# A change to a kernel

A Trainium2 kernel in Tile for eight cores. Each change is traced through the code before it is run; then its result is given, and at the end why.

## The inputs

From the reference program:

~~~python
kernel_name = 'mk_vit_tower_postln_d1_tok_img512_r4_fbab72'
~~~

The reference program's inputs, by name, type and shape, before any split over the cores:

~~~text
x: bfloat16 [64, 84, 84, 3]
L0_tok_conv_w: bfloat16 [16, 16, 15, 128]
L0_tok_conv_b: bfloat16 [128]
L0_tok_gamma: bfloat16 [128]
L0_tok_beta: bfloat16 [128]
L0_tok_dense_w: bfloat16 [128, 128]
L0_tok_dense_b: bfloat16 [128]
L0_attn_K1_w: bfloat16 [128, 128]
L0_attn_K1_b: bfloat16 [128]
L0_attn_Q1_w: bfloat16 [128, 128]
L0_attn_K2_w: bfloat16 [128, 128]
L0_attn_K2_b: bfloat16 [128]
L0_attn_Q2_w: bfloat16 [128, 128]
L0_attn_V_w: bfloat16 [128, 128]
L0_attn_lambda_q1: bfloat16 [8, 1]
L0_attn_lambda_k1: bfloat16 [8, 1]
L0_attn_lambda_q2: bfloat16 [8, 1]
L0_attn_lambda_k2: bfloat16 [8, 1]
L0_attn_gn_w: bfloat16 [128]
L0_attn_gn_b: bfloat16 [128]
L0_attn_out_w: bfloat16 [128, 128]
L0_attn_out_b: bfloat16 [128]
L0_ffn_gfc1_w: bfloat16 [128, 128]
L0_ffn_gfc1_b: bfloat16 [128]
L0_ffn_gfc2_w: bfloat16 [8, 128]
L0_ffn_gfc2_b: bfloat16 [8]
L0_ffn_W1: bfloat16 [512, 128]
L0_ffn_b1: bfloat16 [512]
L0_ffn_W2: bfloat16 [128, 512]
L0_ffn_b2: bfloat16 [128]
L0_ffn_ln_g: bfloat16 [128]
L0_ffn_ln_b: bfloat16 [128]
L0_ffn_tv_W1: bfloat16 [8, 512, 128]
L0_ffn_tv_b1: bfloat16 [8, 512]
L0_ffn_tv_W2: bfloat16 [8, 128, 512]
L0_ffn_tv_b2: bfloat16 [8, 128]
L0_ffn_tv_ln_g: bfloat16 [8, 128]
L0_ffn_tv_ln_b: bfloat16 [8, 128]
~~~

## The kernel

This version passes the check below. Parts that the changes do not touch are left out, as marked.

~~~python
import contextlib
import concourse.bass as bass
from concourse import mybir
from concourse.libnrt import PhysicalAddress
from concourse.replica_groups import logical_to_physical_core_id
from concourse.kernels.custom_comms.operand import get_peer_info
BF = mybir.dt.bfloat16
F32 = mybir.dt.float32
ACT = mybir.ActivationFunctionType
ALU = mybir.AluOpType
AX = mybir.AxisListType
def input_shard_spec():
    c8 = ("core_a", "core_b", "hbm")
    return {"x": (c8, None, None, None), "L0_ffn_tv_W1": (c8, None, None), "L0_ffn_tv_W2": (c8, None, None)}
def _t(h):
    return h[tuple(slice(None) for _ in h.shape)]
def _d(h, offset, dims):
    return bass.AP(_t(h).tensor, offset, [list(d) for d in dims])
def kernel(tc, ins, outs):
    nc = tc.nc
    I = lambda n: ins[n]
    out = outs[0]
    with tc.sbuf_pool(name="sb", bufs=1) as sb, tc.psum_pool(name="ps", bufs=1) as ps:
        ncnt = [0]
        def S(shape, dt, name):
            return sb.tile(shape, dt, name=name)
        def PB(bank, shape, dt, name):
            ncnt[0] += 1
            return ps.tile(shape, dt, name=f"{name}_{ncnt[0]}", offset=2048 * bank)
        def after(*ins):
            es = contextlib.ExitStack()
            for i in ins:
                es.enter_context(tc.issue_after(i.ins))
            return es
        nc.scalar.preload_act_table_set("natural_log_exp_and_others")
        xt = S([40, 5 + 18 * 252], BF, "xt")
        onesq = S([128, 512], BF, "onesq")
# ... lines 38 to 50 left out
        SL = {2: 0, 3: 1, 4: 2, 0: 3}
# ... lines 52 to 57 left out
        ident = S([128, 128], BF, "ident")
        nc.gpsimd.memset(ident[:], 1.0)
        nc.gpsimd.affine_select(out=ident[:], in_=ident[:], compare_op=ALU.is_equal, fill=0.0, base=0,
                                pattern=[[-1, 128]], channel_multiplier=1)
        PBASE = 56
        pm = S([128, 336], BF, "pm")
        nc.vector.memset(pm[:], 0.0)
        nc.vector.tensor_copy(
            pm[:, PBASE:PBASE + 144].rearrange("p (a b) -> p a b", a=8)[:, :, 0:16],
            ident[:].rearrange("p (a b) -> p a b", a=8),
        )
        zt = S([128, 8, 32], BF, "zt")
        qt = S([128, 2, 8, 32], BF, "qt")
        vbd = S([128, 8, 2, 4, 16], BF, "vbd")
        nc.vector.memset(zt[:], 0.0)
        nc.vector.memset(qt[:], 0.0)
        nc.vector.memset(vbd[:], 0.0)
        zer = S([128, 128], BF, "zer")
        nc.vector.memset(zer[:], 0.0)
        cbc = S([128, 1], BF, "cbc")
        nc.gpsimd.dma_start(out=cbc[:], in_=_d(I("L0_tok_conv_b"), 0, [[1, 128], [1, 1]]))
        vec = S([8, 128], BF, "vec")
        for i, n in enumerate(["L0_tok_dense_b", "L0_attn_out_b", "L0_tok_conv_b", "L0_tok_gamma", "L0_tok_beta",
                               "L0_attn_gn_w", "L0_attn_gn_b", "L0_ffn_gfc1_b"]):
            nc.gpsimd.dma_start(out=vec[i:i + 1, :], in_=_d(I(n), 0, [[128, 1], [1, 128]]))
        wn = S([128, 8, 128], BF, "wn")
        wnames = ["L0_attn_Q1_w", "L0_attn_Q2_w", "L0_attn_K1_w", "L0_attn_K2_w", "L0_attn_V_w", "L0_attn_out_w", "L0_ffn_gfc1_w"]
        dw = S([128, 128], BF, "dw")
        nc.sync.dma_start(out=dw[:], in_=_t(I("L0_tok_dense_w")))
        for i, n in enumerate(wnames):
            nc.sync.dma_start(out=wn[:, i, :], in_=_t(I(n)))
        nc.sync.dma_start(out=wn[0:8, 7, :], in_=_t(I("L0_ffn_gfc2_w")))
        w1n = S([128, 2, 4, 128], BF, "w1n")
        w2n = S([128, 2, 512], BF, "w2n")
        nc.sync.dma_start(out=w1n[:, 0, :, :], in_=_d(I("L0_ffn_tv_W1"), 0, [[512, 128], [1, 512]]))
        nc.sync.dma_start(out=w2n[:, 0, :], in_=_d(I("L0_ffn_tv_W2"), 0, [[512, 128], [1, 512]]))
        nc.sync.dma_start(out=w1n[:, 1, :, :], in_=_d(I("L0_ffn_W1"), 0, [[512, 128], [1, 512]]))
        nc.sync.dma_start(out=w2n[:, 1, :], in_=_t(I("L0_ffn_W2")))
        cen = S([128, 128], BF, "cen")
        nc.gpsimd.tensor_scalar_add(cen[:], ident[:], -1.0 / 128.0)
        lamr = S([1, 4, 8], BF, "lamr")
        for i, n in enumerate(["L0_attn_lambda_q1", "L0_attn_lambda_q2", "L0_attn_lambda_k1", "L0_attn_lambda_k2"]):
# ... lines 100 to 103 left out
        nc.gpsimd.dma_start(out=gb2c[:], in_=_d(I("L0_ffn_gfc2_b"), 0, [[1, 8], [1, 1]]))
        lmul = S([1, 2, 8], F32, "lmul")
        nc.gpsimd.tensor_mul(lmul[:], lamr[:, 0:2, :], lamr[:, 2:4, :])
        sel = S([16, 4, 128], BF, "sel")
        nc.gpsimd.memset(sel[:], 0.0)
        nc.gpsimd.tensor_scalar_mul(sel[:].rearrange("r g (a k) -> r g a k", a=4)[:, :, :, 0:25],
                                    bass.AP(ident[:].tensor, 0, [[ident[:].ap[0][0], 16], [1, 4], [4, 4], [0, 25]]), -1.0)
        tvb1 = S([128, 512], BF, "tvb1")
        tvb2 = S([9, 128], BF, "tvb2")
# ... lines 113 to 124 left out
        onef = S([1, 128], F32, "onef")
        xb = xt[:].ap[0][0]
        nc.vector.tensor_copy(xq[:], bass.AP(xt[:].tensor, 2 + 48, [[xb, 40], [252, 18], [1, 54]]))
        for j in (0, 3, 4, 2):
            d_ = xqc[:, SL[j], 0:972].rearrange("p (c r x) -> p c r x", c=3, r=18)
            s_ = bass.AP(xt[:].tensor, 2 + 48 * j, [[xb, 40], [1, 3], [252, 18], [3, 18]])
            if j == 0:
                nc.vector.tensor_copy(d_, s_)
                dv_p = nc.vector.memset(d_[:, :, :, 0:1], 0.0)
            elif j == 2:
                with after(dv_p):
                    nc.vector.tensor_copy(d_[:, 0:2], bass.AP(s_.tensor, s_.offset, [[xb, 40], [1, 2], [252, 18], [3, 18]]))
                nc.scalar.activation(d_[:, 2], bass.AP(s_.tensor, s_.offset + 2, [[xb, 40], [252, 18], [3, 18]]), ACT.Copy)
            else:
                nc.scalar.activation(d_, s_, ACT.Copy)
        nc.vector.memset(tvb1[:], 0.0)
        nc.vector.memset(tvb2c[:], 0.0)
# ... lines 142 to 149 left out
        def xtr(j, t):
            g, c = divmod(t, 3)
            r, n = R0[g] + 1, GR[g]
            m = 18 * n
            if j == 1:
                src = bass.AP(xq[:].tensor, r * 54 + c, [[xq[:].ap[0][0], 40], [3, m]])
            else:
                m = 128
                k = c * 324 + r * 18
                src = xqc[:, SL[j], k:k + 128]
            bk, tt = (0, t) if t < 5 else (1, t - 5)
            return nc.tensor.transpose(xp[0:m, bk, tt * 200 + j * 40:tt * 200 + j * 40 + 40], src, ident[0:40, 0:40])
        SH = [(0, 0), (0, -1), (0, 1), (-1, 0), (1, 0)]
        fp = [PB(4 + g, [128, 384], F32, "fp") for g in range(3)]
        we = [S([128, 384], BF, f"we{g}") for g in range(3)]
        M = [128, 128, 72]
        P0 = [0, 8, 5]
        WS = [wc[:, 0], wc[:, 1], wb[:]]
        pe_x = []
        def fold(g, i0, i1):
            k = 96 if g == 2 else 128
            for i in range(i0, i1):
                a, b = SH[i]
                off = PBASE + (R0[g] - P0[g] - a) * 18 - 1 - b
                pe_x[:] = [nc.tensor.matmul(fp[g][0:M[g], :], pm[0:k, off:off + M[g]], WS[g][:, i, :], start=(i == 0), stop=(i == 4))]
# ... lines 175 to 179 left out
        dv_xk = nc.vector.tensor_copy(xka[0:126, 0:5, :], xp[0:126, 0, 0:1000].rearrange("p (t c) -> p t c", t=5))
        nc.scalar.activation(xkb[0:126, 0:1, :], xp[0:126, 1, 0:200].rearrange("p (t c) -> p t c", t=1), ACT.Copy)
        nc.scalar.activation(xkb[0:72, 1:4, :], xp[0:72, 1, 200:800].rearrange("p (t c) -> p t c", t=3), ACT.Copy)
        with after(dv_xk):
            nc.vector.memset(mrow[:], 0.0)
# ... lines 185 to 193 left out
        for g in range(3):
            with after(*pe_x):
                fold(g, 0, 5)
            if g == 1:
                dv_w1 = nc.vector.tensor_copy(we[g][0:M[g]], fp[g][0:M[g]])
            else:
                nc.scalar.activation(we[g][0:M[g]], fp[g][0:M[g]], ACT.Copy)
        with after(dv_w1):
            nc.vector.memset(gx[:], 1.0)
            for i, (ce, cb) in enumerate([(0.030029296875, 0.76171875), (0.03 - 0.030029296875, 0.76 - 0.76171875)]):
                nc.vector.memset(coef[:, i], ce)
            nc.vector.memset(onef[:], 1.0)
        pq = []
        def P(f, *a, **k):
            with after(*pq):
                pq[:] = [f(*a, **k)]
            return pq[0]
        MM, TR = nc.tensor.matmul, nc.tensor.transpose
        cp = PB(3, [128, 512], F32, "cp")
        yp = PB(7, [128, 200], F32, "yp")
        wp = PB(2, [128, 8, 128], BF, "wp")
        wpk = PB(1, [128, 2, 128], BF, "wpk")
        wqk = S([128, 2, 8, 2, 16], BF, "wqk")
        def wqk_copy(u):
            nc.vector.tensor_copy(wqk[:, u].rearrange("p h m d -> p m h d"), (wp, wpk)[u][:, 0:2, :].rearrange("p m (h d) -> p m h d", h=8))
        for t in range(9):
            g, c = divmod(t, 3)
            K = 18 * GR[g]
            xk = xka[0:K, t, :] if t < 5 else xkb[0:K, t - 5, :]
            P(MM, yp[:], we[g][0:K, c * 128:c * 128 + 128], xk, start=(t == 0), stop=(t == 8))
            if t == 5:
                for i in range(2):
                    P(TR, wp[:, i, :], wn[:, i, :], ident[:])
                wqk_copy(0)
        yb = S([128, 8, 25], BF, "yb")
        ypv = yp[:].rearrange("p (j i b) -> p b i j", j=5, i=5)
        ybv = yb[:].rearrange("p b (i j) -> p b i j", i=5)
        dv_y = nc.vector.tensor_add(ybv, ypv, bass.AP(cbc[:].tensor, 0, [[cbc[:].ap[0][0], 128], [0, 8], [0, 5], [0, 5]]))
        P(MM, cp[:, 272:280], vec[:], ident[0:8, 0:8], start=True, stop=True)
        colb = S([128, 8], BF, "colb")
        ac_c = nc.scalar.activation(colb[:], cp[:, 272:280], ACT.Copy)
        cf = S([128, 8], F32, "cf")
        with after(dv_y):
            dv_z = nc.vector.tensor_copy(cf[:], cp[:, 272:280])
        dwp = PB(0, [128, 128], BF, "dwp")
        P(TR, dwp[:], dw[:], ident[:])
        for i in range(2):
            P(TR, wpk[:, i, :], wn[:, 2 + i, :], ident[:])
        with after(dv_z):
            wqk_copy(1)
        dwT = S([128, 128], BF, "dwT")
        with after(ac_c):
            ac_c = nc.scalar.activation(dwT[:], dwp[:], ACT.Copy)
        P(MM, cp[:, 290:291], dw[:], colb[:, 4:5], start=True, stop=True)
        yc = PB(4, [128, 200], F32, "yc")
        P(MM, yc[:], cen[:], yb[:].rearrange("p b s -> p (b s)"), start=True, stop=True)
        zb = S([128, 1], F32, "zb")
        nc.vector.tensor_add(zb[:], cp[:, 290:291], cf[:, 0:1])
        zbb = S([128, 1], BF, "zbb")
        dv_z = nc.vector.tensor_copy(zbb[:], zb[:])
        sq = S([128, 200], BF, "sq")
        with after(ac_c):
            ac_s = nc.scalar.activation(sq[:], yc[:], ACT.Square)
        wcp = PB(1, [128, 512], F32, "wcp")
        P(MM, wcp[:], dwT[:], wqk[:].rearrange("p u h m d -> p (u h m d)"), start=True, stop=True)
        wcq = S([128, 2, 2, 128], BF, "wcq")
        dv_q = []
        for u in range(2):
            with after(dv_z, *dv_q):
                dv_q.append(nc.vector.tensor_scalar_mul(wcq[:, u].rearrange("p g d -> p (g d)"), wcp[:, 256 * u:256 * u + 256], cf[:, 3:4]))
        vp = PB(5, [128, 200], F32, "vp")
        P(MM, vp[:], onesq[:, 0:128], sq[:], start=True, stop=True)
        wd = S([128, 128], BF, "wd")
        with after(ac_s):
            nc.scalar.activation(wd[:], dw[:], ACT.Copy, scale=cf[:, 3:4])
        rs1 = S([128, 200], F32, "rs1")
        nc.scalar.activation(rs1[:], vp[:], ACT.Ln, bias=1e-3, scale=1.0 / 128.0)
        w_ = wqk[:].rearrange("p u h m d -> p (u h m d)")
        for g in range(2):
            P(MM, cp[:, 284 + g:285 + g], w_[:, g * 128:g * 128 + 128], zbb[:], start=True, stop=True)
        for m in range(2):
            P(MM, cp[:, 286 + m:287 + m], mrow[:, m].rearrange("p a b c -> p (a b c)"), onesq[0:1, 0:1], start=True, stop=True)
        HS = [slice(0, 100), slice(100, 200)]
        yn = S([128, 200], BF, "yn")
        for T in (1, 0):
            ac_x = nc.scalar.activation(rs1[:, HS[T]], rs1[:, HS[T]], ACT.Exp, scale=-0.5)
            with after(*dv_q):
                dv_q.append(nc.vector.tensor_mul(yn[:, HS[T]], yc[:, HS[T]], rs1[:, HS[T]]))
        qkc = S([128, 4], F32, "qkc")
        with after(*dv_q):
            dv_k = nc.vector.tensor_copy(qkc[:], cp[:, 284:288])
        for i in (4, 5):
            P(TR, wp[:, i, :], wn[:, i, :], ident[:])
        wrest = S([128, 392], BF, "wrest")
        with after(ac_x):
            ac_w = nc.scalar.activation(wrest[:, 0:256], wp[:, 4:6, :].rearrange("p i d -> p (i d)"), ACT.Copy)
        wv, wo, wg1, wg2 = wrest[:, 0:128], wrest[:, 128:256], wrest[:, 256:384], wrest[:, 384:392]
        for i, (ce, cb) in enumerate([(0.030029296875, 0.76171875), (0.03 - 0.030029296875, 0.76 - 0.76171875)]):
            nc.gpsimd.affine_select(out=coef[:, i], in_=coef[:, i], compare_op=ALU.is_ge, fill=cb, base=7,
                                    pattern=[[0, 128]], channel_multiplier=-1)
        wown = S([128, 8, 128], BF, "wown")
        wbase = S([128, 8, 128], BF, "wbase")
        wall = S([128, 8, 8, 128], BF, "wall")
        def fw_transpose(u, w, bank):
            tw = PB(bank, [128, 4, 128], F32 if w else BF, "tw")
            for ft in range(4):
                if w == 0:
                    P(TR, tw[:, ft, :], w1n[:, u, ft, :], ident[:])
                else:
                    P(MM, tw[:, ft, :], w2n[:, u, :].rearrange("p (f t) -> p t f", t=4)[:, ft, :], cen[:], start=True, stop=True)
            return tw
        tw0 = fw_transpose(0, 0, 5)
        with after(ac_w):
            nc.scalar.activation(wown[:, 0:2], tw0[:, 0:2], ACT.Copy)
        with after(dv_k):
            nc.vector.tensor_copy(wown[:, 2:4], tw0[:, 2:4])
        qk = {1: [PB(0, [128, 2, 100], F32, "qk1"), PB(1, [128, 2, 100], F32, "qk1")], 0: [PB(2, [128, 2, 100], F32, "qk0"), None]}
        qk = {T: [a[:], b[:] if b is not None else cp[:, 0:200].rearrange("p (u s) -> p u s", u=2)] for T, (a, b) in qk.items()}
        for T in (1, 0):
            for u in range(2):
                for g in range(2):
                    P(MM, qk[T][g][:, u, :], wcq[:, u, g, :], yn[:, HS[T]], start=True, stop=True)
        zp = PB(1, [128, 200], F32, "zp")
        def q_evac(T, g):
            o_, i_ = qt[:, g, 4 * T:4 * T + 4, 0:25], qk[T][g][:, 0, :].rearrange("p (b s) -> p b s", b=4)
            if g == 0:
                return nc.vector.tensor_add(o_, i_, bass.AP(qkc[:].tensor, 0, [[qkc[:].ap[0][0], 128], [0, 4], [0, 25]]))
            return nc.scalar.activation(o_, i_, ACT.Identity, bias=qkc[:, 1:2])
        kbd = [S([128, 2, 200], BF, f"kbd{g}") for g in range(2)]
        def k_evac_v(T, g, m, n):
            k_, q_ = qk[T][g][:, 1, :], qkc[:]
            return nc.vector.tensor_mul(kbd[g][:, m:m + n, HS[T]],
                                        bass.AP(k_.tensor, k_.offset, [[k_.ap[0][0], 128], [0, n], [1, 100]]),
                                        bass.AP(q_.tensor, 2 + m, [[q_.ap[0][0], 128], [1, n], [0, 100]]))
        def k_evac_a(T, g, m):
            return nc.scalar.activation(kbd[g][:, m, HS[T]], qk[T][g][:, 1, :], ACT.Copy, scale=qkc[:, 2 + m:3 + m])
        q_evac(1, 0)
        k_evac_v(1, 0, 0, 2)
        q_evac(1, 1)
        k_evac_a(1, 1, 0)
        k_evac_a(1, 1, 1)
        k_evac_v(0, 1, 1, 1)
        q_evac(0, 0)
        dv_k = k_evac_v(0, 0, 0, 2)
        q_evac(0, 1)
        ac_q = k_evac_a(0, 1, 0)
        sp = PB(4, [128, 4, 512], F32, "sp")
        def scores(T):
            for i4 in range(4):
                b = T * 4 + i4
                for hg in range(2):
                    for a in range(4):
                        o_ = sp[32 * i4:32 * i4 + 32, a, T * 100 + hg * 50:T * 100 + hg * 50 + 50]
                        P(MM, o_, qt[32 * a:32 * a + 32, hg, b, :], kbd[hg][32 * a:32 * a + 32, :, b * 25:b * 25 + 25],
                          start=True, stop=True, tile_position=(32 * a, 32 * i4))
        st1 = PB(0, [128, 4, 4, 25], F32, "st1")
        def scores_t(hg):
            for m in range(2):
                for i4 in range(4):
                    b = 4 + i4
                    for a in range(4):
                        e = slice(32 * a, 32 * a + 32)
                        P(MM, st1[32 * a:32 * a + 25, hg * 2 + m, i4, :], kbd[hg][e, m, b * 25:b * 25 + 25],
                          qt[e, hg, b, 0:25], start=False, stop=False, tile_position=(32 * a, 32 * a))
        c2 = S([128, 1], BF, "c2")
        sv = [sp[:, :, T * 100:T * 100 + 100].rearrange("p a (g k) -> p a g k", k=25) for T in range(2)]
        mx0 = S([128, 4, 4, 1], F32, "mx0")
        mx1 = S([128, 16], BF, "mx1")
        mxT = S([16, 128], BF, "mxT")
        e0 = S([128, 4, 4, 25], F32, "e0")
        at0 = S([128, 2, 2, 4, 32], BF, "at0")
        nc.vector.memset(at0[:], 0.0)
        att = [S([128, 2, 2, 4, 32], BF, "att0"), S([128, 2, 2, 4, 25], BF, "att1")]
        scores(1)
        P(MM, zp[:], wd[:], yn[:], start=True, stop=True)
        with after(ac_q):
            ac_x = nc.scalar.activation(zt[:, :, 0:25], zp[:].rearrange("p (b s) -> p b s", b=8), ACT.Identity, bias=zb[:, 0:1])
        lexp = S([1, 2, 8], F32, "lexp")
        with after(ac_x):
            ac_x = nc.scalar.activation(lexp[:], lmul[:], ACT.Exp)
        lneg = S([1, 8, 1], F32, "lneg")
        nc.gpsimd.tensor_sub(lneg[:, :, 0], lexp[:, 1, :], lexp[:, 0, :])
        nc.gpsimd.tensor_scalar_add(lneg[:], lneg[:], -0.2)
        l16 = S([1, 8, 16], F32, "l16")
        po_l = nc.gpsimd.tensor_copy(l16[:], lneg[:].to_broadcast([1, 8, 16]))
        P(MM, st1[:].rearrange("p g i q -> p (g i q)"), zer[:], onesq[:, 0:400], start=True, stop=False)
        scores_t(0)
        with after(dv_k):
            nc.vector.tensor_reduce(out=mx1[:].rearrange("p (a g) -> p a g", a=4), in_=sv[1], op=ALU.max, axis=AX.X)
        scores(0)
        mt = cp[0:16, 320:448]
        P(MM, mt, mx1[:], ident[:], start=True, stop=True)
        scores_t(1)
        vps = PB(2, [128, 8, 2, 16], F32, "vps")
        for b in range(8):
            for a in range(4):
                P(MM, vps[32 * a:32 * a + 32, b], zt[:, b, :], wv.rearrange("p (g a d) -> p a g d", g=2, a=4)[:, a], start=True, stop=True)
        tw1 = fw_transpose(0, 1, 1)
        nc.vector.tensor_reduce(out=mx0[:, :, :, 0], in_=sv[0], op=ALU.max, axis=AX.X)
        dv_m = nc.vector.tensor_copy(mxT[:], mt)
        with after(dv_m):
            dv_e = nc.vector.tensor_sub(e0[:], sv[0], mx0[:].to_broadcast([128, 4, 4, 25]))
        for a in range(3):
            e = slice(32 * a, 32 * a + 32)
            ac_b = nc.scalar.activation(vbd[e, :, :, a, :], vps[e], ACT.Copy)
        with after(dv_e):
            dv_b = nc.vector.tensor_copy(vbd[96:128, :, :, 3, :], vps[96:128])
        with after(ac_b):
            nc.scalar.activation(at0[:, :, :, :, 0:25].rearrange("p g m a k -> p a (g m) k"), e0[:], ACT.Exp, scale=0.25)
        for g4 in range(4):
            P(MM, st1[:, g4], sel[:, g4, :], mxT[:].rearrange("p (i q) -> p i q", i=4)[:, :, 0:25], start=False, stop=(g4 == 3))
        nc.scalar.activation(att[1][:].rearrange("p g m i q -> p (g m i q)"), st1[:].rearrange("p g i q -> p (g i q)"),
                             ACT.Exp, scale=0.25)
        tp = PB(2, [128, 4, 128], BF, "tp")
        for q in range(4):
            P(TR, tp[:, q, :], at0[:].rearrange("p g m a k -> p (g m) (a k)")[:, q, :], ident[:])
        dv_t = nc.vector.tensor_copy(att[0][:].rearrange("p g m i q -> p (g m i q)"), tp[:].rearrange("p m q -> p (m q)"))
        with after(dv_b):
            nc.vector.tensor_copy(wown[:, 4:8], tw1[:])
        with tc.collective(replica_groups=[list(range(8))], shared_outs=[wall[:]], sems=1) as cc:
            (recv,) = cc.sems
            inc = cc.remote_dma_broadcast_einops(wall[:].rearrange("p e w d -> p e (w d)"), wown[:].rearrange("p w d -> p (w d)"),
                                                 remote_sem=recv, repeat="R p f -> S p R f")
            cc.wait_inc(recv, inc, acquire=[wall[:]])
        gb2f = S([8, 1], F32, "gb2f")
        nc.gpsimd.tensor_copy(gb2f[:], gb2c[:])
        tvm = S([9, 2], F32, "tvm")
        with after(dv_t):
            nc.vector.tensor_reduce(out=tvm[:, 0:1], in_=tvb2[:], op=ALU.add, axis=AX.X)
        nc.gpsimd.tensor_scalar_mul(tvm[:, 1:2], tvm[:, 0:1], 1.0 / 128.0)
        nc.gpsimd.tensor_scalar_sub(tvb2c[0:9], tvb2[:], tvm[:, 1:2])
        o = S([128, 8, 25], F32, "o")
        st = S([128, 2, 8], BF, "st")
        acs, acq = [], []
        ops = {}
        for T in (1, 0):
            atv = att[T][:]
            op = PB([5, 4][T], [128, 2, 2, 4, 32], F32, f"op{T}")
            ops[T] = op
            for hg in range(2):
                h = slice(64 * hg, 64 * hg + 64)
                if True:
                    P(MM, op[h, 1, :, :, 0:25], hones[:], atv[:, hg, :, :, 0:25], start=True, stop=True)
            for hg in range(2):
                h = slice(64 * hg, 64 * hg + 64)
                for i4 in range(4):
                    pe_o = P(MM, op[h, 0, :, i4, 0:25], vbd[:, T * 4 + i4, hg].rearrange("p a d -> p (a d)"),
                                            atv[:, hg, :, i4, 0:25], start=True, stop=True)
        P(MM, cp[:, 313:314], l16[:].rearrange("p a b -> p (a b)"), onef[:, 0:1], start=True, stop=True)
        P(MM, cp[:, 305:313], onesq[0:1, 0:128], gb2r[:], start=True, stop=True)
        pe_o = P(MM, cp[:, 316:317], wo, colb[:, 6:7], start=True, stop=True)
        with after(dv_t):
            lc = S([128, 9], F32, "lc")
            nc.vector.tensor_copy(lc[:], cp[:, 305:314])
            nc.vector.scalar_tensor_tensor(c2[:], cp[:, 316:317], cf[:, 1:2], zb[:], op0=ALU.add, op1=ALU.add)
        with after(pe_o):
            nc.tensor.matmul(cp[0:1, 320:448], c2[:], cen[:], start=True, stop=True)
            nc.tensor.matmul(cp[:, 0:128], dwT[:], cen[:], start=True, stop=True)
            nc.tensor.matmul(cp[:, 128:256], wn[:, 5, :], cen[:], start=True, stop=True)
        with after(pe_o):
            wp2 = PB(2, [128, 136], BF, "wp2")
            nc.tensor.transpose(wp2[:, 0:128], wn[:, 6, :], ident[:])
            nc.tensor.transpose(wp2[:, 128:136], wn[0:8, 7, :], ident[0:8, 0:8])
            lp = PB(6, [128, 256], F32, "lp")
            for i in range(2):
# ... lines 459 to 462 left out
        for T in (1, 0):
            i_ = slice(4 * T, 4 * T + 4)
            op = ops[T]
            rS = S([128, 2, 4, 25], F32, f"rS{T}")
            nc.scalar.activation(rS[:], op[:, 1, :, :, 0:25], ACT.Ln)
            acs.append(nc.scalar.activation(rS[:], rS[:], ACT.Exp, scale=-1.0))
            ow = S([128, 2, 4, 25], F32, f"ow{T}")
            dv_w = nc.vector.tensor_mul(ow[:], op[:, 0, :, :, 0:25], rS[:])
            dvo.append(nc.vector.scalar_tensor_tensor(o[:, i_], ow[:, 1], lc[:, 8:9], ow[:, 0], op0=ALU.mult, op1=ALU.add))
            acq.append(nc.scalar.activation(osq[:, i_], o[:, i_], ACT.Square))
        with nc.allow_low_precision("matmul operand"):
            def sums(k, T):
                i_ = slice(4 * T, 4 * T + 4)
                return nc.vector.tensor_reduce(out=st[:, k, i_], in_=[o, osq][k][:, i_], op=ALU.add, axis=AX.X)
            with after(dv_w):
                dv_s = sums(0, 1)
# ... lines 479 to 481 left out
        with after(*acs):
            nc.scalar.activation(cst[0:1, :], cp[0:1, 320:448], ACT.Copy)
            nc.scalar.activation(wrest[:, 256:392], wp2[:], ACT.Copy)
            wdC = S([128, 128], BF, "wdC")
            nc.scalar.activation(wdC[:], cp[:, 0:128], ACT.Copy, scale=cf[:, 3:4])
            wosC = S([128, 128], BF, "wosC")
        with after(acq[1]):
            nc.scalar.activation(wosC[:], cp[:, 128:256], ACT.Copy, scale=cf[:, 5:6])
            nc.scalar.activation(lng[:].rearrange("p a b -> p (a b)"), lp[:], ACT.Copy)
        gp = PB(4, [128, 16, 1], F32, "gp")
        pe_gp = nc.tensor.matmul(gp[:, :, 0], gmat[:], st[:].rearrange("p a b -> p (a b)"), start=True, stop=True)
        gv = S([128, 8], F32, "gv")
        nc.scalar.activation(gv[:], gp[:, 0:8, 0], ACT.Square, scale=1.0 / 800.0)
        nc.vector.scalar_tensor_tensor(gv[:], gp[:, 8:16, 0], 1.0 / 800.0, gv[:], op0=ALU.mult, op1=ALU.subtract)
        grs = S([128, 8, 1], F32, "grs")
        nc.scalar.activation(grs[:, :, 0], gv[:], ACT.Ln, bias=1e-5)
        ac_g = nc.scalar.activation(grs[:], grs[:], ACT.Exp, scale=-0.5)
        oc = S([128, 8, 25], F32, "oc")
        nc.vector.scalar_tensor_tensor(oc[:], gp[:, 0:8, :].to_broadcast([128, 8, 25]), -1.0 / 800.0, o[:], op0=ALU.mult, op1=ALU.add)
        on = S([128, 25, 8], BF, "on")
        nc.vector.tensor_mul(on[:].rearrange("p s b -> p b s"), oc[:], grs[:].to_broadcast([128, 8, 25]))
        with after(pe_gp):
            twb = [fw_transpose(1, w, w) for w in range(2)]
        with after(ac_g):
            nc.scalar.activation(wbase[:, 0:4], twb[0][:], ACT.Copy)
        hx = S([128, 25, 8], BF, "hx")
        hxf = hx[:].rearrange("p s b -> p (s b)")
        def warm(n):
            w = PB(2, [128, 128], F32, "w")
            for _ in range(n):
                nc.tensor.matmul(w[:], onesq[:, 0:128], onesq[:, 0:128], start=True, stop=True)
        rp = PB(6, [128, 200], F32, "rp")
        nc.tensor.matmul(rp[:], cst[:], onesq[:, 0:200], start=True, stop=False)
        nc.tensor.matmul(rp[:], wdC[:], yn[:].rearrange("p (b s) -> p s b", b=8), start=False, stop=False)
        warm(2)
        pe_rp = nc.tensor.matmul(rp[:], wosC[:], on[:].rearrange("p s b -> p (s b)"), start=False, stop=True)
        s2 = S([128, 200], BF, "s2")
        ac_s2 = nc.scalar.activation(s2[:], rp[:], ACT.Square)
        with after(ac_s2):
            nc.scalar.activation(wbase[:, 4:8], twb[1][:], ACT.Copy)
        rb = S([128, 200], BF, "rb")
        nc.vector.tensor_copy(rb[:], rp[:])
        with after(pe_rp):
            warm(4)
        v2 = PB(5, [128, 200], F32, "v2")
        pe_v2 = nc.tensor.matmul(v2[:], onesq[:, 0:128], s2[:], start=True, stop=True)
        r2 = S([128, 25, 8], F32, "r2")
        r2f = r2[:].rearrange("p s b -> p (s b)")
        def hv(ap, T):
            return ap.rearrange("p (s b) -> p s b", b=8)[:, :, 4 * T:4 * T + 4]
        for T in range(2):
            nc.scalar.activation(hv(r2f, T), hv(v2[:], T), ACT.Ln, bias=1e-5, scale=1.0 / 128.0)
        for T in range(2):
            nc.scalar.activation(hv(r2f, T), hv(r2f, T), ACT.Exp, scale=-0.5)
        with after(pe_v2):
            warm(2)
# ... lines 538 to 540 left out
        for T in range(2):
# ... lines 542 to 544 left out
        G = S([128, 8, 8], BF, "G")
        xg = S([128, 8, 25, 8], BF, "xg")
        def gscale(dst, src, e0=0, e1=8):
            n = e1 - e0
            s_ = bass.AP(src.tensor, src.offset, [[src.ap[0][0], 128], [0, n], [8, 25], [1, 8]])
            g_ = bass.AP(G[:].tensor, 8 * e0, [[G[:].ap[0][0], 128], [8, n], [0, 25], [1, 8]])
            return nc.vector.tensor_mul(dst[:, e0:e1], s_, g_)
        ghr = S([128, 25, 8], F32, "ghr")
        ghrf = ghr[:].rearrange("p s b -> p (s b)")
        ghs = S([128, 8], F32, "ghs")
        for T in range(2):
            nc.scalar.activation(hv(ghrf, T), hv(ghm[:], T), ACT.Relu, bias=cf[:, 7:8])
            nc.vector.tensor_reduce(out=ghs[:, 4 * T:4 * T + 4], in_=hv(ghrf, T).rearrange("p s b -> p b s"), op=ALU.add, axis=AX.X)
        pr = S([128, 8, 8], BF, "pr")
        wg2b = bass.AP(wrest[:].tensor, 384, [[wrest[:].ap[0][0], 128], [1, 8], [0, 8]])
        ghsb = bass.AP(ghs[:].tensor, 0, [[ghs[:].ap[0][0], 128], [0, 8], [1, 8]])
        nc.vector.tensor_mul(pr[:], wg2b, ghsb)
        ghb = S([128, 8], BF, "ghb")
        nc.gpsimd.tensor_copy(ghb[:], ghs[:])
        gq = PB(6, [128, 64], F32, "gq")
        FB = [0, 5, 4, 1]
        pe_f = [None]
        fps = []
        with after(pe_gh):
            warm(12)
        for ft in range(4):
            fps.append(PB(FB[ft], [128, 200], F32, f"f1{ft}"))
            pe_fb = nc.tensor.matmul(fps[ft][:], wbase[:, ft, :], hxf, start=True, stop=False)
        with after(pe_fb):
            pe_gq = nc.tensor.matmul(gq[:, 0:64], onesq[:, 0:128], pr[:].rearrange("p e b -> p (e b)"), start=True, stop=True)
        gq2 = PB(7, [8, 8], F32, "gq2")
        with after(pe_gq):
            nc.tensor.matmul(gq2[:], wg2, ghb[:], start=True, stop=True)
        gb = bass.AP(lc[:].tensor, 0, [[lc[:].ap[0][0], 128], [1, 8], [0, 8]])
        nc.vector.scalar_tensor_tensor(G[:], gq[:, 0:64].rearrange("p (e b) -> p e b", e=8), 1.0 / 25.0, gb, op0=ALU.mult, op1=ALU.add)
        for e0, e1 in [(0, 1), (1, 3), (3, 8)]:
            dv_x = gscale(xg[:], hx[:], e0, e1)
        gqb = bass.AP(gq2[:].tensor, gq2[:].offset, [[gq2[:].ap[0][0], 8], [0, 25], [1, 8]])
        nc.scalar.activation(gx[0:8], gqb, ACT.Identity, bias=gb2f[:, 0:1], scale=1.0 / 25.0)
        gxf = gx[:].rearrange("p s b -> p (s b)")
        H = [(0, 128), (128, 200)]
# ... lines 586 to 588 left out
        hg_ = [S([128, 8, 25, 8], BF, f"hg{ft}") for ft in range(4)]
        def f1e(ft, e0, e1):
            for e in range(e0, e1):
                pe_f[0] = nc.tensor.matmul(fps[ft][:], wall[:, e, ft, :], xg[:, e].rearrange("p s b -> p (s b)"), start=False, stop=(e == 7))
        def f1(ft, e0):
            f1e(ft, e0, 8)
            nc.scalar.activation(hr[:, ft, :], fps[ft][:], ACT.Relu)
            src = hr[:, ft, :]
            for e0 in ([0, 4] if ft == 3 else [0]):
                gscale(hg_[ft][:], src, e0, e0 + 4 if ft == 3 else 8)
# ... lines 599 to 602 left out
            def mm(tok, w, **kw):
                if u == 0:
                    return nc.tensor.matmul(fo[0][:], tok, w, **kw)
                return nc.tensor.matmul(foT[:], w, tok, **kw)
# ... lines 607 to 629 left out
        def f1b(ft):
            pe_f[0] = nc.tensor.matmul(fps[ft][:], tvb1[:].rearrange("p (f t) -> p t f", t=4)[:, ft, :], gxf, start=False, stop=False)
# ... lines 632 to 642 left out
        for ft, e0 in [(0, 3), (1, 3), (2, 0), (3, 0)]:
# ... lines 644 to 652 left out
        def rstd(varap, name):
            r = S([varap.shape[0], 1], F32, name)
            nc.scalar.activation(r[:], varap, ACT.Ln, bias=1e-5)
            nc.scalar.activation(r[:], r[:], ACT.Exp, scale=-0.5)
            return r
        SP_ = [(0, 16), (16, 9)]
        N = [128, 72]
# ... lines 660 to 665 left out
        def dv(f, *a, **k):
            with after(*last):
                last[:] = [f(*a, **k)]
        def sq3(u):
            s3 = S([N[u], 128], F32, f"s3{u}")
            nc.scalar.activation(s3[:], fo[u][:], ACT.Square, accum_out=r3[u][:])
            nc.scalar.activation(r3[u][:], r3[u][:], ACT.Ln, bias=1e-5, scale=1.0 / 128.0)
            nc.scalar.activation(r3[u][:], r3[u][:], ACT.Exp, scale=-0.5)
        def gain(u):
            dv(nc.vector.tensor_mul, t1[u][:], fo[u][:], lng[0:N[u], 0, :])
        def resid(u):
            dv(nc.vector.scalar_tensor_tensor, t2[u][:], t1[u][:], r3[u][:, 0:1], hl[u][0:N[u]], op0=ALU.mult, op1=ALU.add)
        def bn(u):
            dv(nc.vector.bn_stats, s6[u][:], t2[u][:])
        def aggr(u):
            dv(nc.vector.bn_aggr, mv[u][:], s6[u][:])
        def fin(u):
            r = rstd(mv[u][:, 1:2], f"r4{u}")
            dv(nc.vector.tensor_scalar, mine[u][:], t2[u][:], mv[u][:, 0:1], r[:, 0:1], op0=ALU.subtract, op1=ALU.mult)
# ... lines 685 to 716 left out
~~~

## The check

Each version is built for the chip and then run in the instruction-level simulator with its race detector on. The run must end, and the outputs must be finite and agree with the reference within bounds. A version can fail by a data race, a semaphore race, a deadlock, NaN or inf, wrong values, a read of memory that it has not written, or a refusal by the build. The simulator fills memory that was never written with NaN and refuses most reads of bytes that still belong to an earlier tile. Tile gives a tile its slot at its first write; tiles of one tag take their slots in the order in which the code first writes them, while other ready work may be reordered; a deadlock over slots is found when the kernel is built. The race detector takes semaphore waits and drains, with what follows from them, as order. Queue order serves between TensorE's matmuls and transposes, except in the row-tile case below; on another engine it does not order a compute instruction's write after an earlier compute instruction's read, whatever the distance. It also counts as data races, when nothing orders them, two engines on one PSUM bank and 32-partition quadrant, reads included; two matmuls from different row tiles of one tiling mode into one bank and quadrant; and two Pool instructions in which different Q7 cores both read or both write the same 16 partitions, the cores being counted from each operand's start partition. A wait on an engine's compute instruction covers its earlier compute instructions. Most reads of SBUF or PSUM bytes last written under another tensor's name are refused, padding included.

## Change 1, to the kernel above

~~~diff
--- before.py
+++ after.py
@@ -235,39 +235,45 @@
         cf = S([128, 8], F32, "cf")
         with after(dv_y):
             dv_z = nc.vector.tensor_copy(cf[:], cp[:, 272:280])
+        for i in range(2):
+            P(TR, wpk[:, i, :], wn[:, 2 + i, :], ident[:])
         dwp = PB(0, [128, 128], BF, "dwp")
         P(TR, dwp[:], dw[:], ident[:])
-        for i in range(2):
-            P(TR, wpk[:, i, :], wn[:, 2 + i, :], ident[:])
         with after(dv_z):
             wqk_copy(1)
         dwT = S([128, 128], BF, "dwT")
         with after(ac_c):
             ac_c = nc.scalar.activation(dwT[:], dwp[:], ACT.Copy)
-        P(MM, cp[:, 290:291], dw[:], colb[:, 4:5], start=True, stop=True)
         yc = PB(4, [128, 200], F32, "yc")
         P(MM, yc[:], cen[:], yb[:].rearrange("p b s -> p (b s)"), start=True, stop=True)
+        P(MM, cp[:, 290:291], dw[:], colb[:, 4:5], start=True, stop=True)
         zb = S([128, 1], F32, "zb")
         nc.vector.tensor_add(zb[:], cp[:, 290:291], cf[:, 0:1])
         zbb = S([128, 1], BF, "zbb")
-        dv_z = nc.vector.tensor_copy(zbb[:], zb[:])
+        dq = [nc.vector.tensor_copy(zbb[:], zb[:])]
+        aq = []
+        def D(f, *a, **k):
+            with after(*dq):
+                dq[:] = [f(*a, **k)]
+            return dq[0]
+        def A(*a, **k):
+            with after(*aq):
+                aq[:] = [nc.scalar.activation(*a, **k)]
+            return aq[0]
         sq = S([128, 200], BF, "sq")
         with after(ac_c):
-            ac_s = nc.scalar.activation(sq[:], yc[:], ACT.Square)
+            A(sq[:], yc[:], ACT.Square)
         wcp = PB(1, [128, 512], F32, "wcp")
         P(MM, wcp[:], dwT[:], wqk[:].rearrange("p u h m d -> p (u h m d)"), start=True, stop=True)
         wcq = S([128, 2, 2, 128], BF, "wcq")
-        dv_q = []
         for u in range(2):
-            with after(dv_z, *dv_q):
-                dv_q.append(nc.vector.tensor_scalar_mul(wcq[:, u].rearrange("p g d -> p (g d)"), wcp[:, 256 * u:256 * u + 256], cf[:, 3:4]))
+            D(nc.vector.tensor_scalar_mul, wcq[:, u].rearrange("p g d -> p (g d)"), wcp[:, 256 * u:256 * u + 256], cf[:, 3:4])
         vp = PB(5, [128, 200], F32, "vp")
         P(MM, vp[:], onesq[:, 0:128], sq[:], start=True, stop=True)
         wd = S([128, 128], BF, "wd")
-        with after(ac_s):
-            nc.scalar.activation(wd[:], dw[:], ACT.Copy, scale=cf[:, 3:4])
+        A(wd[:], dw[:], ACT.Copy, scale=cf[:, 3:4])
         rs1 = S([128, 200], F32, "rs1")
-        nc.scalar.activation(rs1[:], vp[:], ACT.Ln, bias=1e-3, scale=1.0 / 128.0)
+        A(rs1[:], vp[:], ACT.Ln, bias=1e-3, scale=1.0 / 128.0)
         w_ = wqk[:].rearrange("p u h m d -> p (u h m d)")
         for g in range(2):
             P(MM, cp[:, 284 + g:285 + g], w_[:, g * 128:g * 128 + 128], zbb[:], start=True, stop=True)
@@ -276,17 +282,14 @@
         HS = [slice(0, 100), slice(100, 200)]
         yn = S([128, 200], BF, "yn")
         for T in (1, 0):
-            ac_x = nc.scalar.activation(rs1[:, HS[T]], rs1[:, HS[T]], ACT.Exp, scale=-0.5)
-            with after(*dv_q):
-                dv_q.append(nc.vector.tensor_mul(yn[:, HS[T]], yc[:, HS[T]], rs1[:, HS[T]]))
+            A(rs1[:, HS[T]], rs1[:, HS[T]], ACT.Exp, scale=-0.5)
+            D(nc.vector.tensor_mul, yn[:, HS[T]], yc[:, HS[T]], rs1[:, HS[T]])
         qkc = S([128, 4], F32, "qkc")
-        with after(*dv_q):
-            dv_k = nc.vector.tensor_copy(qkc[:], cp[:, 284:288])
+        D(nc.vector.tensor_copy, qkc[:], cp[:, 284:288])
         for i in (4, 5):
             P(TR, wp[:, i, :], wn[:, i, :], ident[:])
         wrest = S([128, 392], BF, "wrest")
-        with after(ac_x):
-            ac_w = nc.scalar.activation(wrest[:, 0:256], wp[:, 4:6, :].rearrange("p i d -> p (i d)"), ACT.Copy)
+        A(wrest[:, 0:256], wp[:, 4:6, :].rearrange("p i d -> p (i d)"), ACT.Copy)
         wv, wo, wg1, wg2 = wrest[:, 0:128], wrest[:, 128:256], wrest[:, 256:384], wrest[:, 384:392]
         for i, (ce, cb) in enumerate([(0.030029296875, 0.76171875), (0.03 - 0.030029296875, 0.76 - 0.76171875)]):
             nc.gpsimd.affine_select(out=coef[:, i], in_=coef[:, i], compare_op=ALU.is_ge, fill=cb, base=7,
@@ -302,31 +305,37 @@
                 else:
                     P(MM, tw[:, ft, :], w2n[:, u, :].rearrange("p (f t) -> p t f", t=4)[:, ft, :], cen[:], start=True, stop=True)
             return tw
-        tw0 = fw_transpose(0, 0, 5)
-        with after(ac_w):
-            nc.scalar.activation(wown[:, 0:2], tw0[:, 0:2], ACT.Copy)
-        with after(dv_k):
-            nc.vector.tensor_copy(wown[:, 2:4], tw0[:, 2:4])
-        qk = {1: [PB(0, [128, 2, 100], F32, "qk1"), PB(1, [128, 2, 100], F32, "qk1")], 0: [PB(2, [128, 2, 100], F32, "qk0"), None]}
-        qk = {T: [a[:], b[:] if b is not None else cp[:, 0:200].rearrange("p (u s) -> p u s", u=2)] for T, (a, b) in qk.items()}
+        for h in range(2):
+            tw = PB(6 + h, [128, 2, 128], BF, "tw")
+            for i in range(2):
+                P(TR, tw[:, i, :], w1n[:, 0, 2 * h + i, :], ident[:])
+            if h:
+                D(nc.vector.tensor_copy, wown[:, 2:4], tw[:])
+            else:
+                A(wown[:, 0:2], tw[:], ACT.Copy)
+        q0 = PB(2, [128, 2, 200], F32, "q0")
+        qk = {1: [PB(g, [128, 2, 100], F32, "qk1")[:] for g in range(2)],
+              0: [q0[:, 0, :].rearrange("p (u s) -> p u s", u=2), cp[:, 0:200].rearrange("p (u s) -> p u s", u=2)]}
         for T in (1, 0):
-            for u in range(2):
-                for g in range(2):
+            for g in range(2):
+                for u in range(2):
                     P(MM, qk[T][g][:, u, :], wcq[:, u, g, :], yn[:, HS[T]], start=True, stop=True)
-        zp = PB(1, [128, 200], F32, "zp")
+        zp = q0[:, 1, :]
+        P(MM, zp, wd[:], yn[:], start=True, stop=True)
         def q_evac(T, g):
             o_, i_ = qt[:, g, 4 * T:4 * T + 4, 0:25], qk[T][g][:, 0, :].rearrange("p (b s) -> p b s", b=4)
             if g == 0:
-                return nc.vector.tensor_add(o_, i_, bass.AP(qkc[:].tensor, 0, [[qkc[:].ap[0][0], 128], [0, 4], [0, 25]]))
-            return nc.scalar.activation(o_, i_, ACT.Identity, bias=qkc[:, 1:2])
+                D(nc.vector.tensor_add, o_, i_, bass.AP(qkc[:].tensor, 0, [[qkc[:].ap[0][0], 128], [0, 4], [0, 25]]))
+            else:
+                A(o_, i_, ACT.Identity, bias=qkc[:, 1:2])
         kbd = [S([128, 2, 200], BF, f"kbd{g}") for g in range(2)]
         def k_evac_v(T, g, m, n):
             k_, q_ = qk[T][g][:, 1, :], qkc[:]
-            return nc.vector.tensor_mul(kbd[g][:, m:m + n, HS[T]],
-                                        bass.AP(k_.tensor, k_.offset, [[k_.ap[0][0], 128], [0, n], [1, 100]]),
-                                        bass.AP(q_.tensor, 2 + m, [[q_.ap[0][0], 128], [1, n], [0, 100]]))
+            D(nc.vector.tensor_mul, kbd[g][:, m:m + n, HS[T]],
+              bass.AP(k_.tensor, k_.offset, [[k_.ap[0][0], 128], [0, n], [1, 100]]),
+              bass.AP(q_.tensor, 2 + m, [[q_.ap[0][0], 128], [1, n], [0, 100]]))
         def k_evac_a(T, g, m):
-            return nc.scalar.activation(kbd[g][:, m, HS[T]], qk[T][g][:, 1, :], ACT.Copy, scale=qkc[:, 2 + m:3 + m])
+            A(kbd[g][:, m, HS[T]], qk[T][g][:, 1, :], ACT.Copy, scale=qkc[:, 2 + m:3 + m])
         q_evac(1, 0)
         k_evac_v(1, 0, 0, 2)
         q_evac(1, 1)
@@ -334,15 +343,16 @@
         k_evac_a(1, 1, 1)
         k_evac_v(0, 1, 1, 1)
         q_evac(0, 0)
-        dv_k = k_evac_v(0, 0, 0, 2)
+        k_evac_v(0, 0, 0, 2)
+        A(zt[:, :, 0:25], zp.rearrange("p (b s) -> p b s", b=8), ACT.Identity, bias=zb[:, 0:1])
         q_evac(0, 1)
-        ac_q = k_evac_a(0, 1, 0)
+        k_evac_a(0, 1, 0)
         sp = PB(4, [128, 4, 512], F32, "sp")
-        def scores(T):
+        def scores(T, a0, a1):
             for i4 in range(4):
                 b = T * 4 + i4
                 for hg in range(2):
-                    for a in range(4):
+                    for a in range(a0, a1):
                         o_ = sp[32 * i4:32 * i4 + 32, a, T * 100 + hg * 50:T * 100 + hg * 50 + 50]
                         P(MM, o_, qt[32 * a:32 * a + 32, hg, b, :], kbd[hg][32 * a:32 * a + 32, :, b * 25:b * 25 + 25],
                           start=True, stop=True, tile_position=(32 * a, 32 * i4))
@@ -359,57 +369,54 @@
         sv = [sp[:, :, T * 100:T * 100 + 100].rearrange("p a (g k) -> p a g k", k=25) for T in range(2)]
         mx0 = S([128, 4, 4, 1], F32, "mx0")
         mx1 = S([128, 16], BF, "mx1")
+        mx1v = mx1[:].rearrange("p (a g) -> p a g", a=4)
         mxT = S([16, 128], BF, "mxT")
         e0 = S([128, 4, 4, 25], F32, "e0")
         at0 = S([128, 2, 2, 4, 32], BF, "at0")
-        nc.vector.memset(at0[:], 0.0)
+        D(nc.vector.memset, at0[:], 0.0)
         att = [S([128, 2, 2, 4, 32], BF, "att0"), S([128, 2, 2, 4, 25], BF, "att1")]
-        scores(1)
-        P(MM, zp[:], wd[:], yn[:], start=True, stop=True)
-        with after(ac_q):
-            ac_x = nc.scalar.activation(zt[:, :, 0:25], zp[:].rearrange("p (b s) -> p b s", b=8), ACT.Identity, bias=zb[:, 0:1])
+        AH = [slice(0, 2), slice(2, 4)]
+        scores(1, 0, 4)
+        for h in AH:
+            D(nc.vector.tensor_reduce, out=mx1v[:, h], in_=sv[1][:, h], op=ALU.max, axis=AX.X)
         lexp = S([1, 2, 8], F32, "lexp")
-        with after(ac_x):
-            ac_x = nc.scalar.activation(lexp[:], lmul[:], ACT.Exp)
+        A(lexp[:], lmul[:], ACT.Exp)
+        vps = PB(1, [128, 8, 2, 16], F32, "vps")
+        for b in range(8):
+            for a in range(4):
+                P(MM, vps[32 * a:32 * a + 32, b], zt[:, b, :], wv.rearrange("p (g a d) -> p a g d", g=2, a=4)[:, a], start=True, stop=True)
+        for a in range(4):
+            e = slice(32 * a, 32 * a + 32)
+            A(vbd[e, :, :, a, :], vps[e], ACT.Copy)
+        scores(0, 0, 2)
+        D(nc.vector.tensor_reduce, out=mx0[:, 0:2, :, 0], in_=sv[0][:, 0:2], op=ALU.max, axis=AX.X)
+        scores(0, 2, 4)
+        D(nc.vector.tensor_reduce, out=mx0[:, 2:4, :, 0], in_=sv[0][:, 2:4], op=ALU.max, axis=AX.X)
+        mt = cp[0:16, 320:448]
+        P(MM, mt, mx1[:], ident[:], start=True, stop=True)
+        D(nc.vector.tensor_copy, mxT[:], mt)
+        P(MM, st1[:].rearrange("p g i q -> p (g i q)"), zer[:], onesq[:, 0:400], start=True, stop=False)
+        scores_t(0)
+        scores_t(1)
+        at0v = at0[:, :, :, :, 0:25].rearrange("p g m a k -> p a (g m) k")
+        for h in AH:
+            D(nc.vector.tensor_sub, e0[:, h], sv[0][:, h], mx0[:, h].to_broadcast([128, 2, 4, 25]))
+            A(at0v[:, h], e0[:, h], ACT.Exp, scale=0.25)
+        for g4 in range(4):
+            P(MM, st1[:, g4], sel[:, g4, :], mxT[:].rearrange("p (i q) -> p i q", i=4)[:, :, 0:25], start=False, stop=(g4 == 3))
+        A(att[1][:].rearrange("p g m i q -> p (g m i q)"), st1[:].rearrange("p g i q -> p (g i q)"), ACT.Exp, scale=0.25)
+        tp = PB(2, [128, 4, 128], BF, "tp")
+        tw1 = fw_transpose(0, 1, 1)
+        for q in range(4):
+            P(TR, tp[:, q, :], at0[:].rearrange("p g m a k -> p (g m) (a k)")[:, q, :], ident[:])
+        D(nc.vector.tensor_copy, wown[:, 4:6], tw1[:, 0:2])
+        dv_t = D(nc.vector.tensor_copy, att[0][:].rearrange("p g m i q -> p (g m i q)"), tp[:].rearrange("p m q -> p (m q)"))
+        A(wown[:, 6:8], tw1[:, 2:4], ACT.Copy)
         lneg = S([1, 8, 1], F32, "lneg")
         nc.gpsimd.tensor_sub(lneg[:, :, 0], lexp[:, 1, :], lexp[:, 0, :])
         nc.gpsimd.tensor_scalar_add(lneg[:], lneg[:], -0.2)
         l16 = S([1, 8, 16], F32, "l16")
         po_l = nc.gpsimd.tensor_copy(l16[:], lneg[:].to_broadcast([1, 8, 16]))
-        P(MM, st1[:].rearrange("p g i q -> p (g i q)"), zer[:], onesq[:, 0:400], start=True, stop=False)
-        scores_t(0)
-        with after(dv_k):
-            nc.vector.tensor_reduce(out=mx1[:].rearrange("p (a g) -> p a g", a=4), in_=sv[1], op=ALU.max, axis=AX.X)
-        scores(0)
-        mt = cp[0:16, 320:448]
-        P(MM, mt, mx1[:], ident[:], start=True, stop=True)
-        scores_t(1)
-        vps = PB(2, [128, 8, 2, 16], F32, "vps")
-        for b in range(8):
-            for a in range(4):
-                P(MM, vps[32 * a:32 * a + 32, b], zt[:, b, :], wv.rearrange("p (g a d) -> p a g d", g=2, a=4)[:, a], start=True, stop=True)
-        tw1 = fw_transpose(0, 1, 1)
-        nc.vector.tensor_reduce(out=mx0[:, :, :, 0], in_=sv[0], op=ALU.max, axis=AX.X)
-        dv_m = nc.vector.tensor_copy(mxT[:], mt)
-        with after(dv_m):
-            dv_e = nc.vector.tensor_sub(e0[:], sv[0], mx0[:].to_broadcast([128, 4, 4, 25]))
-        for a in range(3):
-            e = slice(32 * a, 32 * a + 32)
-            ac_b = nc.scalar.activation(vbd[e, :, :, a, :], vps[e], ACT.Copy)
-        with after(dv_e):
-            dv_b = nc.vector.tensor_copy(vbd[96:128, :, :, 3, :], vps[96:128])
-        with after(ac_b):
-            nc.scalar.activation(at0[:, :, :, :, 0:25].rearrange("p g m a k -> p a (g m) k"), e0[:], ACT.Exp, scale=0.25)
-        for g4 in range(4):
-            P(MM, st1[:, g4], sel[:, g4, :], mxT[:].rearrange("p (i q) -> p i q", i=4)[:, :, 0:25], start=False, stop=(g4 == 3))
-        nc.scalar.activation(att[1][:].rearrange("p g m i q -> p (g m i q)"), st1[:].rearrange("p g i q -> p (g i q)"),
-                             ACT.Exp, scale=0.25)
-        tp = PB(2, [128, 4, 128], BF, "tp")
-        for q in range(4):
-            P(TR, tp[:, q, :], at0[:].rearrange("p g m a k -> p (g m) (a k)")[:, q, :], ident[:])
-        dv_t = nc.vector.tensor_copy(att[0][:].rearrange("p g m i q -> p (g m i q)"), tp[:].rearrange("p m q -> p (m q)"))
-        with after(dv_b):
-            nc.vector.tensor_copy(wown[:, 4:8], tw1[:])
         with tc.collective(replica_groups=[list(range(8))], shared_outs=[wall[:]], sems=1) as cc:
             (recv,) = cc.sems
             inc = cc.remote_dma_broadcast_einops(wall[:].rearrange("p e w d -> p e (w d)"), wown[:].rearrange("p w d -> p (w d)"),
~~~

### Trace

1. Hunks in order.
- Hunk 1: `wpk` transposes (bank 1) move ahead of `dwp` (bank 0). The `cp[:, 290:291]` matmul moves after `yc` (bank 4). Helpers `D` and `A` chain DVE and ACT with `issue_after`.
- Hunk 2: `yn`, `qkc` and `wrest` use the helpers.
- Hunk 3: `tw0` in bank 5 becomes two `tw` tiles in banks 6 and 7. `qk0` and `zp` merge into `q0`, bank 2. The g and u loops swap, and the `zp` matmul moves forward.
- Hunk 4: `zt` evacuation moves before `q_evac(0, 1)`, and `scores` takes an `a` range.
- Hunk 5: the softmax is in halves; `vps` goes to bank 1, `vbd` goes wholly to ACT, `tw1` is evacuated by two engines, and `lneg`/`l16` move later.

2. Helpers. `D` passes `*a, **k` through and returns `dq[0]`; `A` does likewise with the activation. Is `aq` empty at the first `A`? Yes: `after()` then enters nothing, and the outer `with after(ac_c)` supplies the edge. Both lists hold one instruction, so each later call names its predecessor. `dv_t = D(...)` yields an instruction, as `after(dv_t)` needs. Removed names include `dv_z` (after its use by `wqk_copy(1)`), `dv_q`, `ac_s`, `ac_x`, `ac_w`, `dv_k`, `ac_q`, `dv_m`, `dv_e`, `dv_b` and `ac_b`. No printed later line reads them; lines 459-462, 479-481 and others are not shown.

3. Hunk 1 order. `wqk_copy(1)` reads `wpk`, written two transposes earlier. `wcp`, also bank 1, is first written after that copy in the code. `zb` reads `cp[:, 290:291]` after the moved matmul, which still precedes the `tensor_add`. `yc` needs `yb`, added before. No reader passes its writer.

4. Bank 6 and 7 for `tw`. Who holds them? Bank 6 held `fp[2]`, read by `we[2]`; bank 7 held `yp`, read by `dv_y`. Both reads come earlier in the code. Trip h=0 transposes `w1n[:, 0, 0]` and `[.., 1]` into `wown[:, 0:2]` by ACT; h=1 takes 2 and 3 into `wown[:, 2:4]` by DVE. The shapes are [128, 2, 128] on both sides. Each tile is 512 bytes, and a BF16 transpose of 128 contiguous columns fills aligned words. `sp` covers banks 4 to 7 and is first written in `scores(1, 0, 4)`, after both copies, so its slot waits only on earlier reads.

5. `q0`: [128, 2, 200] F32 is 1600 bytes in bank 2. `wp` held that bank; its last read is the `wrest` copy, earlier. `qk[0][0]` is columns 0-199 and `zp` columns 200-399. Every matmul there is `start=True, stop=True`. The Trainium skill's PSUM page says `first_mm` clears the bits of the whole bank and leaves data; no group in `q0` continues after another's start, so no sum is lost.

6. Can DVE and ACT read `q0` together? `q_evac(0, 0)` and `k_evac_v(0, 0, 0, 2)` are DVE reads of bank 2, and the `zt` activation is an ACT read of bank 2. That pairing would be a collision on different columns too. Both views belong to one tile, and Tile orders any same-bank pair of two engines within a tensor, so a semaphore separates them. The same serves `cp` (`k_evac_v(0, 1, 1, 1)` against `q_evac(0, 1)`) and `tw1` halves on DVE and ACT. The former separate tiles are not needed for order.

7. View arithmetic. `k_ = qk[0][0][:, 1, :]` has offset 100 in `q0` and pitch from `k_.ap[0][0]`; the hand-built AP uses both, with `[0, n], [1, 100]`. `zp.rearrange` acts on an AP, [128, 200] to [128, 8, 25], matching `zt[:, :, 0:25]`. `qk[1]` entries are `PB(...)[:]`, APs as used.

8. `scores`. First trip of (1, 0, 4): i4=0, b=4, hg=0, a=0 writes partitions 0-31 of bank 4, columns 100-149. Middle: i4=2, hg=1, a=2 writes partitions 64-95 of bank 6, columns 150-199. Last: i4=3, hg=1, a=3, bank 7. Row tile a always has its own bank 4+a, so no two row tiles meet in one bank and quadrant. `scores(0, 0, 2)` fills banks 4 and 5 completely for T=0; `mx0[:, 0:2]` reads those banks only, while `scores(0, 2, 4)` writes 6 and 7. The second reduce reads after those. The DVE read of `sv[1]` against the PE write of columns 0-99 in the same banks is again within one tile.

9. Softmax shapes. `mx1v[:, h]` is [128, 2, 4] and `sv[1][:, h]` is [128, 2, 4, 25]. `mx0[:, 0:2, :, 0]` agrees. `e0[:, h]` takes `mx0[:, h].to_broadcast([128, 2, 4, 25])` from [128, 2, 4, 1]. `at0v[:, h]` selects a, the second axis after `p a (g m) k`, as does `e0[:, h]`. `at0` is zeroed by a chained memset before the Exp, so the padding that `tp` transposes is written.

10. `st1`, bank 0: `zer` opens with `start=True` over 400 columns, then `scores_t(0)`, `scores_t(1)` and four `sel` matmuls, all without start. `qk[1][0]` was read earlier. Row tile a writes only quadrant a. Now `sel` (K=16, all 128 output partitions) directly follows `scores_t(1)`, where `vps` and `tw1` stood between. Could row tile 0 meet row tile 3 in quadrant 3? The tile shapes differ: `scores_t` is placed as 32-row, 32-column tiles, `sel` has 128 output columns, so this is not one tiling mode, and the check's race rule names one mode. Queue order then serves. This is the least certain place; the Trainium skill does not say how modes follow one another.

11. `vps`, bank 1: `qk[1][1]` is read by `q_evac(1, 1)` and two `k_evac_a`, all earlier; `zt` is evacuated earlier too. All four vbd activations have equal [32, 8, 2, 16] sides; partition start 96 matches. `tw1` in bank 1 is first written after those reads. `tp` in bank 2 comes after the `zt` read of `q0`. `tw1` precedes `tp` in the P chain, and neither needs the other.

12. Cycle test. Every `issue_after` edge, data edge and slot release found points backward in code order: `mt` needs `mx1` from D, `mxT` needs `mt`, `sel` needs `mxT`, the Exp of `st1` needs `sel`, and `tp` needs `at0`. Code order satisfies all, so no wait closes a loop.

13. Pool: `lneg`, its add and `l16` all start at partition 0 on one partition, one core; `lexp` is written before. `l16` is still read by the later `cp[:, 313:314]` matmul. `wown` 0:2, 2:4, 4:6 and 6:8 are all written before the broadcast reads it. `att[0]` and `att[1]` are full before `op`.

14. Weighing: no printed line breaks. The riskiest new access is the ACT read of `zp` in the bank of `qk[0][0]`, closed by `q0 = PB(2, [128, 2, 200], F32, "q0")` being one tile whose accesses Tile orders. Residual doubt lies in `sel` after `scores_t(1)` and in unseen uses of dropped names. The version is expected to pass.

Verdict before the run: it passes the check (chance of passing: 85 in 100).

### Result

The version passed the check.

## Why change 1 passed

A near version deadlocked:

~~~text
concourse.bass_interp.DeadlockException: Deadlock detected!
Tile tw_23_606 (needed by I-607, InstMatmult from kernel.py::209) is waiting for a slot of tag 'offset=6144 bytes=2048 bufs=1 align_bytes=32' of pool 'ps' (bufs=1); all of that tag's slots are held by cp_6_303.
If the tiles on a line above must be live at the same time, raise bufs= for their tag or give some of them another tag.
If tiles on the same bytes must be live at the same time, give one of them other bytes, for example with offset= or a larger ring window.
Core 0, ins I-608, InstMatmult from kernel.py::209 deadlocked waiting for instruction I-607, InstMatmult from kernel.py::209 to start in instruction I-608
[cut]
~~~

From that version to this one:

~~~diff
--- before.py
+++ after.py
@@ -407,5 +407,5 @@
         A(att[1][:].rearrange("p g m i q -> p (g m i q)"), st1[:].rearrange("p g i q -> p (g i q)"), ACT.Exp, scale=0.25)
         tp = PB(2, [128, 4, 128], BF, "tp")
-        tw1 = fw_transpose(0, 1, 3)
+        tw1 = fw_transpose(0, 1, 1)
         for q in range(4):
             P(TR, tp[:, q, :], at0[:].rearrange("p g m a k -> p (g m) (a k)")[:, q, :], ident[:])
~~~

The easiest place to break was the bank of `tw1`. Its four matmuls go through `P`, so every later `P` matmul is issued after them. A bank can be reused only once the tile in it has had its last access, and the trace of the code must make that possible before `tw1` is first written.

The line that keeps it right is `tw1 = fw_transpose(0, 1, 1)`. Bank 1 was last held by `vps`, whose only readers are the four `A(vbd[e, :, :, a, :], vps[e], ACT.Copy)`. These wait only on work that stands ahead of `tw1` in the code (the `vps` matmuls, the ScalarE chain and what feeds it, the memset of `vbd`), so the slot comes free.

The near version asked for bank 3: 2048 × 3 = 6144, the offset in the message, and [128, 4, 128] in F32 is 2048 bytes. The message names `cp_6_303` as holder. `cp` is still needed later: `P(MM, cp[:, 313:314], ...)`, then `lc`, `cst`, `wdC` and `wosC`. The matmuls that feed these come after `tw1`, on the `P` chain or behind one of its matmuls through `after(pe_o)`, while `tw1` waits for `cp` to end; the cycle closes. The holder and waiter come from the message; the later uses come from the code. Tile found it while building, so nothing would reach a chip.

The trace in hindsight. Step 11 decided it: it puts `vps`, then `tw1`, in bank 1 and sets the first write of `tw1` after the reads of what stood there. Step 12 says that "every `issue_after` edge, data edge and slot release found points backward" but lists no slot; it holds for `tw1` in bank 1, and the near run shows that it would fail with `tw1` in bank 3, a contrast that the trace never weighed. Step 14 ranked the `zp` read in `q0` higher, a place closed by one tile holding both views. The pass settles, for the simulator, the doubts about `sel` directly after `scores_t(1)` and about the dropped names in left-out lines, which step 2 left open.

To carry over. When a change moves a PSUM tile's allocation or its first write, find the last access of the tile now holding that bank, and check that no matmul it needs is chained behind the new tile's own first write.
